# A change to a kernel

A Trainium2 kernel in raw Bass. Each change is traced through the code before it is run; then its result is given, and at the end why.

## The inputs

From the reference program:

~~~python
kernel_name = 'mk_vit_tower_d1_tok_img512_r4_fbbe28'
~~~

The reference program's inputs, by name, type and shape:

~~~text
x: float32 [8, 1, 128, 128]
L0_tok_W1_w: float32 [128, 256]
L0_tok_W1_b: float32 [128]
L0_tok_W1_sw: float32 [128, 256]
L0_tok_W1_sb: float32 [128]
L0_tok_W2_w: float32 [128, 256]
L0_tok_W2_b: float32 [128]
L0_tok_W2_sw: float32 [128, 256]
L0_tok_W2_sb: float32 [128]
L0_tok_W3_w: float32 [128, 128]
L0_tok_W3_b: float32 [128]
L0_tok_eps_in1: float32 [256]
L0_tok_eps_out1: float32 [128]
L0_tok_eps_in2: float32 [256]
L0_tok_eps_out2: float32 [128]
L0_attn_Wqkv: float32 [384, 128]
L0_attn_bqkv: float32 [384]
L0_attn_Wproj: float32 [128, 128]
L0_attn_bproj: float32 [128]
L0_ffn_ln_g: float32 [128]
L0_ffn_ln_b: float32 [128]
L0_ffn_wg_group: float32 [128, 4]
L0_ffn_wg_inner: float32 [4, 128, 8]
L0_ffn_W1: float32 [4, 8, 128, 512]
L0_ffn_b1: float32 [4, 8, 512]
L0_ffn_W2: float32 [4, 8, 512, 128]
L0_ffn_b2: float32 [4, 8, 128]
L0_ffn_gln_g: float32 [4, 128]
L0_ffn_gln_b: float32 [4, 128]
~~~

## The kernel

This version passes the check below. Parts that the changes do not touch are left out, as marked.

~~~python
from contextlib import ExitStack
import numpy as np
import concourse.bass as bass
from concourse import mybir
F32 = mybir.dt.float32
F16 = mybir.dt.float16
ALU = mybir.AluOpType
ACT = mybir.ActivationFunctionType
AX = mybir.AxisListType
P = 128
IMG, PIX, PATCH = 8, 128, 16
SIDE = PIX // PATCH
L = SIDE * SIDE
N = IMG * L
NC = N // P
FEAT = PATCH * PATCH
KF = FEAT // P
D = 128
HEADS = 8
HD = D // HEADS
G, E, H = 4, 8, 512
HC = H // P
SETS = G + 1
EPS = 1e-5
TINY = 2.0 ** -60
WCOLS = HC + 2 * H
WSPLIT = 4
AHEAD = 2
STEPS = E * HC
LAG = 6
OUT_LAG = 2
RING = 8
# ... lines 33 to 44 stand in the diff
        where[name] = slice(at, at + width)
        at += width
# ... lines 47 to 54 stand in the diff
MID_AT, MID_W = columns(MID_PARTS)
FFN_AT, FFN_W = columns(FFN_PARTS)
def vit_tower(nc, tok_in, x_in, mid_in, ffn_in, experts, out):
    ctx = ExitStack()
    with ctx:
        def sb(name, shape, dt=F32):
            return ctx.enter_context(nc.sbuf_tensor(name, shape, dt))
        def sem(name):
            return ctx.enter_context(nc.semaphore(name))
        bank = [ctx.enter_context(nc.psum_tensor(f"bank{i}", [P, 512], F32)) for i in range(8)]
        gates_dram = nc.dram_tensor("gates_t", [G * E, N], F32)
        tok = sb("tok", [P, TOK_W])
# ... lines 67 to 71 left out
        def md(name):
            return mid[:, MID_AT[name]]
# ... lines 74 to 89 left out
        gate_r = sb("gate_r", [P, N])
        gated = sb("gated", [P, N])
        pe_b3 = sb("pe_b3", [P, D])
        h0 = sb("h0", [P, NC, D])
        h0_bproj = sb("h0_bproj", [P, NC, D])
        stats = sb("stats", [P, NC, 6])
        mv = sb("mv", [P, NC, 2])
        small = sb("small", [P, 8, NC])
        xhat = sb("xhat", [P, NC, D])
        xhatT = sb("xhatT", [P, N])
# ... lines 100 to 106 stand in the diff
        probs_both = sb("probs_both", [P, 2, NC, HEADS * L])
        probs, probsT = probs_both[:, 0], probs_both[:, 1]
        h_lo_store = sb("h_lo_store", [P, NC, N])
        sum_log, sum_inv = gate_u, gate_r
        attnT = sb("attnT", [P, N])
        h1 = sb("h1", [P, NC, D])
        inp = sb("inp", [P, NC, D])
        zhat = sb("zhat", [P, NC, D])
        zhatT = sb("zhatT", [P, N])
        zT = sb("zT", [P, N])
# ... lines 117 to 124 left out
        first = sb("first", [P, NC, SETS, E])
        second = sb("second", [P, NC, SETS, E])
        gates = sb("gates", [P, NC, SETS, E])
        top = sb("top", [P, 8, NC * SETS])
        gatesT = sb("gatesT", [SETS * E, N])
        out_acc = sb("out_acc", [P, NC, D])
# ... lines 131 to 137 stand in the diff
        o_gated = sb("o_gated", [P, 2, N])
        moeT = sb("moeT", [P, G, N])
        moe_sumT = sb("moe_sumT", [P, N])
        y_stats = sb("y_stats", [P, NC, 6])
# ... lines 142 to 148 stand in the diff
        gates_stored, out_stored = sem("gates_stored"), sem("out_stored")
        dve_chain, act_chain, pool_chain = sem("dve_chain"), sem("act_chain"), sem("pool_chain")
        noise_ready, noise_root = sem("noise_ready"), sem("noise_root")
        weights_noisy = sem("weights_noisy")
        gate_mm, inner_mm = sem("gate_mm"), sem("inner_mm")
        cap_ready, u_ready = sem("cap_ready"), sem("u_ready")
        gate_copied, n_ready, m_ready = sem("gate_copied"), sem("n_ready"), sem("m_ready")
        denom_inverse, mn_ready = sem("denom_inverse"), sem("mn_ready")
        constants_set = sem("constants_set")
        gated_ready, h0_mm, h0_ready = sem("gated_ready"), sem("h0_mm"), sem("h0_ready")
        h0b_ready = sem("h0b_ready")
        var_ready, root_ready = sem("var_ready"), sem("root_ready")
        xhat_ready, xhatT_mm, xhatT_ready = sem("xhat_ready"), sem("xhatT_mm"), sem("xhatT_ready")
        qk_mm, v_mm = sem("qk_mm"), sem("v_mm")
        rot_ready, q_ready, k_ready = sem("rot_ready"), sem("q_ready"), sem("k_ready")
        k_heads_dve, k_heads_act, v_ready = sem("k_heads_dve"), sem("k_heads_act"), sem("v_ready")
        scores_mm, shifted_ready, probs_ready = sem("scores_mm"), sem("shifted_ready"), sem("probs_ready")
        sums_mm, sums_inverse = sem("sums_mm"), sem("sums_inverse")
        probsT_mm, probsT_ready = sem("probsT_mm"), sem("probsT_ready")
        attn_mm, attn_ready, proj_mm = sem("attn_mm"), sem("attn_ready"), sem("proj_mm")
# ... lines 169 to 173 left out
        logits_mm, gap_ready, gap_exp = sem("logits_mm"), sem("gap_ready"), sem("gap_exp")
        gates_ready, gatesT_mm, gatesT_ready = sem("gates_ready"), sem("gatesT_mm"), sem("gatesT_ready")
        b2_mm, moe_seeded, seed_out_mm = sem("b2_mm"), sem("moe_seeded"), sem("seed_out_mm")
        w_hi_ready, w_lo_ready = sem("w_hi_ready"), sem("w_lo_ready")
        up_done, relu_done = sem("up_done"), sem("relu_done")
        act_hi_done = sem("act_hi_done")
        hi_done, split_done, down_done = sem("hi_done"), sem("split_done"), sem("down_done")
# ... lines 181 to 184 left out
        ident = md("ident")
        def half_cols(half):
            return slice(half * N // 2, (half + 1) * N // 2)
        block = ctx.enter_context(nc.Block())
        def wide(ap, shape):
            return ap.to_broadcast(shape)
# ... lines 191 to 199 stand in the diff
            sync.dma_start(ffn[:], ffn_in).then_inc(ffn_landed, 16)
            for e in range(1, E):
                sync.dma_start(w_stage[:, e, :], experts[e]).then_inc(w_landed[e], 16)
# ... lines 203 to 205 left out
            for e in range(E):
                sync.dma_start(iw_rows[:, e, :], gates_dram[e:e + 1, :].to_broadcast([P, N])).then_inc(iw_landed[e], 16)
            with sync.Fori(1, G) as g:
                for e in range(E):
# ... lines 210 to 213 left out
                    sync.dma_start(w_stage[:, e, :], experts[bass.ds(expert, 1), :, :].squeeze(0)).then_inc(w_landed[e], 16)
                    sync.wait_ge(o_gated_ready, through)
                    sync.sem_inc(held, 1)
                    sync.dma_start(iw_rows[:, e, :], gates_dram[bass.ds(expert, 1), :].to_broadcast([P, N])).then_inc(iw_landed[e], 16)
            for e in range(AHEAD):
                sync.wait_ge(w_lo_ready, (G - 1) * E + e + 1)
                sync.wait_ge(relu_done, (G - 1) * STEPS + HC * (e + 1))
                sync.dma_start(w_stage[:, e, 0:HC], experts[e, :, 0:HC]).then_inc(w_landed[e], 16)
# ... lines 222 to 226 left out
        def _(pe):
            def keep_warm(n, spare):
                for _ in range(n):
                    nc.tensor.matmul(bank[spare][:], warm[:, 0:P], warm[:], start=True, stop=True)
            pe.wait_ge(constants_set, 1)
            keep_warm(WARM[0], 7)
            pe.wait_ge(x_landed, 16)
            wn = w_noisy[:].rearrange("p (k w h) -> p k w h", k=KF, w=2)
            for w, done in ((0, gate_mm), (1, inner_mm)):
                pe.wait_ge(weights_noisy, w + 1)
                for half in range(2):
                    for k in range(KF):
                        mm = nc.tensor.matmul(bank[2 * w + half][:, 0:N // 2], wn[:, k, w, :], patches[:, k, half_cols(half)],
                                              start=(k == 0), stop=(k == KF - 1))
                    mm.then_inc(done, 1)
            keep_warm(WARM[1], 7)
            pe.wait_ge(mid_landed, 16)
            for c in range(NC):
                pe.wait_ge(gated_ready, c // 2 + 1)
                nc.tensor.matmul(bank[4 + c // 2][:, c * P:(c + 1) * P], gated[:, c * P:(c + 1) * P], md("w3T"), start=True, stop=True).then_inc(h0_mm, 1)
            keep_warm(WARM[2], 0)
            for c in range(NC):
                pe.wait_ge(xhat_ready, c + 1)
                nc.tensor.transpose(bank[6 + c // 2][:, c * P:(c + 1) * P], xhat[:, c, :], ident).then_inc(xhatT_mm, 1)
            pe.wait_ge(xhatT_ready, 2)
            for i in range(4):
                w = mid[:, MID_AT["wqkvT"].start + i * D:MID_AT["wqkvT"].start + (i + 1) * D]
                nc.tensor.matmul(bank[4 + i][:], w, xhatT[:], start=True, stop=True).then_inc(qk_mm, 1)
            wv = mid[:, MID_AT["wqkvT"].start + 4 * D:MID_AT["wqkvT"].start + 5 * D]
# ... lines 256 to 275 stand in the diff
                if c < NC:
                    pe.wait_ge(probs_ready, c + 1)
                    for hp in range(4):
                        mm = nc.tensor.transpose(bank[PT_BANK[c]][:, hp * P:(hp + 1) * P], probs[:, c, hp * P:(hp + 1) * P], ident)
                    mm.then_inc(probsT_mm, 1)
                if c >= 1:
                    pe.wait_ge(probsT_ready, c)
                    for hp in range(4):
                        mm = nc.tensor.matmul(bank[SUM_BANK[(c - 1) // 2]][hp * 32:(hp + 1) * 32, (c - 1) * P:c * P], md("parmask")[:, hp * 32:(hp + 1) * 32],
                                              probsT[:, c - 1, hp * P:(hp + 1) * P], start=True, stop=True)
                    mm.then_inc(sums_mm, 1)
                    for half in range(2):
                        b = 2 * (c - 1) + half
                        for hp in range(4):
                            mm = nc.tensor.matmul(bank[ATTN_BANK[(c - 1) // 2]][hp * 32:(hp + 1) * 32, b * L:(b + 1) * L],
                                                  v_heads[:, b, hp * 32:(hp + 1) * 32],
# ... lines 292 to 300 stand in the diff
            def gate_logits():
                pe.wait_ge(wgi_lo_ready, 1)
                for c in range(NC):
                    cols = slice(c * P, (c + 1) * P)
# ... lines 305 to 309 left out
                for c in range(NC):
                    mm = nc.tensor.matmul(bank[6][:, c * G:(c + 1) * G], zhatT[:, c * P:(c + 1) * P], ff("wg"), start=True, stop=True)
                mm.then_inc(logits_mm, 1)
            def up(g, s):
                e, c = divmod(s, HC)
                if c == 0:
                    pe.wait_ge(w_hi_ready, g * E + (e + 1))
# ... lines 317 to 321 left out
                nc.tensor.matmul(bank[c][:], w_lo[:, e % WSPLIT, cols], z_hi[:], start=False, stop=True).then_inc(up_done, 1)
            def down(g, s):
                e, c = divmod(s, HC)
                pe.wait_ge(split_done, g * STEPS + (s + 1))
# ... lines 326 to 331 left out
                nc.tensor.matmul(o[:], w_lo[:, e % WSPLIT, cols], h_hi[:, e % 2, c, :], start=False, stop=(c == HC - 1)).then_inc(down_done, 1)
            def back(g):
                pe.wait_ge(o_summed, g * E)
                for c in range(NC):
                    nc.tensor.transpose(bank[6][:, c * P:(c + 1) * P], moe_sumT[:, c * P:(c + 1) * P], ident).then_inc(yT_mm, 1)
# ... lines 337 to 344 left out
            def gates_turn():
                pe.wait_ge(gates_ready, 1)
                for c in range(NC):
                    mm = nc.tensor.transpose(bank[7][0:SETS * E, c * P:(c + 1) * P], gates[:, c].rearrange("p s e -> p (s e)"), ident)
                mm.then_inc(gatesT_mm, 1)
# ... lines 350 to 355 left out
            def out_bias():
                pe.wait_ge(moe_seeded, G)
                for c in range(NC):
                    mm = nc.tensor.matmul(bank[7][:, c * P:(c + 1) * P], gatesT[:, c * P:(c + 1) * P],
                                          ffn[0:SETS * E, FFN_AT["gln_b"]], start=True, stop=True)
                mm.then_inc(seed_out_mm, 1)
            def group(g):
                for s in range(STEPS):
                    if isinstance(g, int):
# ... lines 365 to 367 left out
                        up(g, s)
                        if s == LOGITS_STEP:
# ... lines 370 to 376 stand in the diff
                        if s == SEED_STEP + 4 * G:
                            out_bias()
                    else:
                        up(g, s)
                        down(g, s - LAG)
# ... lines 382 to 390 left out
        def _(act):
            chain = [0]
            def link(ins):
                chain[0] += 1
                ins.then_inc(act_chain, 1)
                act.wait_ge(act_chain, chain[0])
            def root(src, tmp, dst, ready):
                link(nc.scalar.activation(tmp, src, ACT.Ln))
                nc.scalar.activation(dst, tmp, ACT.Exp, scale=-0.5).then_inc(ready, 1)
            def split_hi(e):
                nc.scalar.activation(w_hi[:, e % WSPLIT, :], w_stage[:, e, HC:], ACT.Copy).then_inc(w_hi_ready, 1)
# ... lines 402 to 405 left out
            nc.scalar.activation(noise_abs[:], noise_log[:], ACT.Exp, scale=-0.5).then_inc(noise_root, 1)
            def gate_exp(half):
                act.wait_ge(cap_ready, half + 1)
                nc.scalar.activation(gate_u[:, half_cols(half)], gate_cap[:, half_cols(half)], ACT.Exp).then_inc(u_ready, 1)
            def gate_copy(half):
                nc.scalar.activation(gate_in[:, half_cols(half)], bank[half][:, 0:N // 2], ACT.Identity, bias=b_noisy[:, 0:1]).then_inc(gate_copied, 1)
            def denominator(half):
                act.wait_ge(n_ready, half + 1)
                link(nc.scalar.activation(gate_cap[:, half_cols(half)], gate_n[:, half_cols(half)], ACT.Ln, bias=ln_bias[:, 1:2]))
                nc.scalar.activation(gate_r[:, half_cols(half)], gate_cap[:, half_cols(half)], ACT.Exp, scale=-1.0).then_inc(denom_inverse, 1)
            gate_exp(0)
            gate_copy(0)
            gate_exp(1)
# ... lines 419 to 425 stand in the diff
            nc.scalar.activation(wgi_hi[:], ff("wgi"), ACT.Copy).then_inc(wgi_hi_ready, 1)
            act.wait_ge(var_ready, 1)
            root(small[:, 0, :], small[:, 1, :], small[:, 2, :], root_ready)
# ... lines 429 to 436 stand in the diff
                act.wait_ge(probsT_mm, c + 1)
                nc.scalar.activation(probsT[:, c, :], bank[PT_BANK[c]][:], ACT.Copy).then_inc(probsT_ready, 1)
            def inverse_sums(half):
                cols = slice(half * N // 2, (half + 1) * N // 2)
                act.wait_ge(sums_mm, 2 * half + 2)
                link(nc.scalar.activation(sum_log[:, cols], bank[SUM_BANK[half]][:, cols], ACT.Ln))
                nc.scalar.activation(sum_inv[:, cols], sum_log[:, cols], ACT.Exp, scale=-1.0).then_inc(sums_inverse, 1)
            for c in range(NC):
                act.wait_ge(shifted_ready, c + 1)
                nc.scalar.activation(probs[:, c, :], shifted[:, c, :], ACT.Exp, scale=float(HD) ** -0.5).then_inc(probs_ready, 1)
# ... lines 447 to 453 left out
            for half in range(2):
                act.wait_ge(zT_ready, half + 1)
                nc.scalar.activation(z_hi[:, half_cols(half)], zT[:, half_cols(half)], ACT.Copy).then_inc(z_hi_ready, 1)
            for half in range(2):
                nc.scalar.activation(zhatT[:, half_cols(half)], bank[4 + half][:, half_cols(half)], ACT.Copy).then_inc(zhatT_ready, 1)
# ... lines 459 to 466 stand in the diff
                    act.wait_ge(y_var_ready, g)
                nc.scalar.activation(y_small[:, 1, :], y_small[:, 0, :], ACT.Ln).then_inc(y_root_ready, 1)
                act.wait_ge(y_root_ready, 2 * g - 1)
                nc.scalar.activation(y_small[:, 2, :], y_small[:, 1, :], ACT.Exp, scale=-0.5).then_inc(y_root_ready, 1)
# ... lines 471 to 480 stand in the diff
                        split_hi(n % E)
# ... lines 482 to 491 stand in the diff
            with act.Fori(1, G) as g:
                group(g)
            y_root(G)
        @block.gpsimd
        def _(pool):
            def split_lo(e):
                nc.gpsimd.tensor_tensor(w_lo[:, e % WSPLIT, :], w_stage[:, e, HC:], w_hi[:, e % WSPLIT, :], ALU.subtract).then_inc(w_lo_ready, 1)
# ... lines 499 to 502 left out
            pool.sem_inc(constants_set, 1)
            for half in range(2):
# ... lines 505 to 511 stand in the diff
            nc.gpsimd.tensor_tensor(wgi_lo[:], ff("wgi"), wgi_hi[:], ALU.subtract).then_inc(wgi_lo_ready, 1)
            pool.wait_ge(mid_landed, 16)
            pool.wait_ge(h0_ready, 2)
# ... lines 515 to 520 stand in the diff
                if isinstance(g, int):
                    g, e = g + e // E, e % E
                if isinstance(g, int) and g == 0 and e in (0, E - 1):
                    pool.wait_ge(moe_seeded, G if e else 1)
                pool.wait_ge(o_gated_ready, g * E + (e + 1))
                if not (isinstance(g, int) and g == 0 and e == 0):
                    pool.wait_ge(o_summed, g * E + e)
                if isinstance(g, int):
# ... lines 529 to 531 left out
                pool.sem_inc(held, 1)
                nc.gpsimd.tensor_tensor(moe_sumT[:] if e % E == E - 1 else acc, acc, o_gated[:, e % 2, :], ALU.add).then_inc(o_summed, 1)
            def group(g):
# ... lines 535 to 542 stand in the diff
            for e in range(-OUT_LAG, -1):
                sum_output(G, e)
        @block.vector
        def _(dve):
            chain = [0]
            def link(ins):
                chain[0] += 1
                ins.then_inc(dve_chain, 1)
                dve.wait_ge(dve_chain, chain[0])
            def newton(ve, y, t, out_):
                link(nc.vector.scalar_tensor_tensor(t, y, -0.5, y, ALU.mult, ALU.mult))
                link(nc.vector.tensor_tensor(t, t, ve, ALU.mult))
                link(nc.vector.scalar_tensor_tensor(out_, t, 1.5, y, ALU.add, ALU.mult))
            def variance():
                for c in range(NC):
# ... lines 558 to 564 stand in the diff
            f_in = noise_f[:, 0:KF * 2]
            f_out = noise_f[:, KF * 2:KF * 2 + 2]
# ... lines 567 to 572 stand in the diff
                    i = 2 * k + w
                    cols = slice(i * D, (i + 1) * D)
                    ins = nc.vector.scalar_tensor_tensor(w_noisy[:, cols], w_noise[:, cols], f_in[:, i:i + 1], tk("w")[:, cols], ALU.mult, ALU.add)
                ins.then_inc(weights_noisy, 1)
            link(nc.vector.tensor_tensor(b_noisy[:], tk("sb"), f_out, ALU.mult))
            link(nc.vector.tensor_tensor(b_noisy[:], b_noisy[:], tk("b"), ALU.add))
            dve.wait_ge(mid_landed, 16)
            link(nc.vector.tensor_tensor(pe_b3[:], md("pe"), md("b3"), ALU.add))
            for half in range(2):
                cols = half_cols(half)
                dve.wait_ge(gate_mm, half + 1)
                nc.vector.tensor_scalar(gate_cap[:, cols], bank[half][:, 0:N // 2], b_noisy[:, 0:1], 20.0, ALU.add, ALU.min).then_inc(cap_ready, 1)
            for half in range(2):
                cols = half_cols(half)
                dve.wait_ge(u_ready, half + 1)
                nc.vector.scalar_tensor_tensor(gate_n[:, cols], gate_u[:, cols], 2.0, gate_u[:, cols], ALU.add, ALU.mult).then_inc(n_ready, 1)
            def gate_inner(half):
# ... lines 590 to 593 left out
                nc.vector.scalar_tensor_tensor(gate_in_inner[:, cols], bank[2 + half][:, 0:N // 2], b_noisy[:, 1:2], gate_in[:, cols], ALU.add, ALU.mult).then_inc(m_ready, 1)
            gate_inner(0)
            refine = {}
            for step in range(4):
                for half in range(2):
# ... lines 599 to 601 left out
                    if step == 0:
                        dve.wait_ge(denom_inverse, half + 1)
                        ins = nc.vector.scalar_tensor_tensor(gate_u[:, cols], gate_n[:, cols], 2.0, gate_r[:, cols], ALU.add, ALU.mult)
                    if step == 1:
                        ins = nc.vector.scalar_tensor_tensor(gate_u[:, cols], gate_u[:, cols], 2.0, gate_r[:, cols], ALU.subtract, ALU.mult)
# ... lines 607 to 609 left out
                    if step < 2:
                        chain[0] += 1
                        ins.then_inc(dve_chain, 1)
# ... lines 613 to 616 left out
            for half in range(2):
                cs = slice(2 * half, 2 * half + 2)
                dve.wait_ge(h0_mm, 2 * half + 2)
                nc.vector.tensor_tensor(h0[:, cs], bank[4 + half][:].rearrange("p (c d) -> p c d", c=NC)[:, cs],
                                        pe_b3[:].unsqueeze(1).to_broadcast([P, 2, D]), ALU.add).then_inc(h0_ready, 1)
                dve.wait_ge(h0_ready, half + 1)
                for c in range(2 * half, 2 * half + 2):
                    ins = nc.vector.bn_stats(stats[:, c, :], h0[:, c, :])
# ... lines 625 to 628 left out
            for c in range(NC):
                nc.vector.tensor_scalar(xhat[:, c, :], h0[:, c, :], mv[:, c, 0:1], small[:, 6, c:c + 1], ALU.subtract, ALU.mult).then_inc(xhat_ready, 1)
            for n, (i, name, table) in enumerate([(0, "q", "cos"), (0, "qs", "sin"), (1, "k", "cos"), (1, "ks", "sin")]):
# ... lines 632 to 634 left out
                turned = (nc.vector.scalar_tensor_tensor(dst[:, i, :].rearrange("p (b l) -> p b l", b=IMG), bank[4 + src][:].rearrange("p (b l) -> p b l", b=IMG),
                                                    mid[:, MID_AT["bqkv"].start + src:MID_AT["bqkv"].start + src + 1],
                                                    md(table).unsqueeze(1).to_broadcast([P, IMG, L]), ALU.add, ALU.mult))
                if i == 0:
                    turned.then_inc(rot_ready, 1)
                elif table == "cos":
                    turned.then_inc(dve_chain, 1)
                    chain[0] += 1
                else:
# ... lines 644 to 650 stand in the diff
                dve.wait_ge(v_mm, i + 1)
                nc.vector.tensor_tensor(v_heads[:, 4 * i:4 * i + 4, :], bank[i][:].rearrange("p (b d) -> p b d", b=4),
                                        md("parmask").unsqueeze(1).to_broadcast([P, 4, D]), ALU.mult).then_inc(v_ready, 1)
            for c in range(NC):
                dve.wait_ge(scores_mm, c + 1)
                s3 = bank[2 + c][:].rearrange("p (h k) -> p h k", h=HEADS)
                link(nc.vector.tensor_reduce(row_max[:, c, :], s3, AX.X, ALU.max))
                nc.vector.tensor_tensor(shifted[:, c, :].rearrange("p (h k) -> p h k", h=HEADS), s3,
                                        wide(row_max[:, c, :].unsqueeze(2), [P, HEADS, L]), ALU.subtract).then_inc(shifted_ready, 1)
            for half in range(2):
                cols = slice(half * N // 2, (half + 1) * N // 2)
                dve.wait_ge(attn_mm, 2 * half + 2)
                dve.wait_ge(sums_inverse, half + 1)
                nc.vector.tensor_tensor(attnT[:, cols], bank[ATTN_BANK[half]][:, cols], sum_inv[:, cols], ALU.mult).then_inc(attn_ready, 1)
            dve.wait_ge(h0b_ready, 1)
# ... lines 666 to 672 stand in the diff
            variance()
            nc.vector.tensor_scalar(small[:, 1, :], mv[:, :, 1], 1.0 + EPS, EPS * EPS, ALU.mult, ALU.add).then_inc(var_ready, 1)
            dve.wait_ge(root_ready, 2)
            dve.wait_ge(var_ready, 3)
            newton(small[:, 0:2, :], small[:, 4:6, :], small[:, 2:4, :], small[:, 6:8, :])
            for c in range(NC):
                nc.vector.tensor_scalar(zhat[:, c, :], h1[:, c, :], mv[:, c, 0:1], small[:, 7, c:c + 1], ALU.subtract, ALU.mult).then_inc(zhat_ready, 1)
# ... lines 680 to 682 left out
            for half in range(2):
                cols = half_cols(half)
                dve.wait_ge(zT_mm, 2 * half + 2)
                nc.vector.tensor_scalar(zT[:, cols], bank[4 + half][:, cols], ff("ln_g"), ff("ln_b"), ALU.mult, ALU.add).then_inc(zT_ready, 1)
            for half in range(2):
                cols = half_cols(half)
                dve.wait_ge(z_hi_ready, half + 1)
                nc.vector.tensor_tensor(z_lo[:, cols], zT[:, cols], z_hi[:, cols], ALU.subtract).then_inc(z_lo_ready, 1)
# ... lines 691 to 709 left out
            nc.vector.tensor_tensor(top[:, 4, :], top[:, 2, :], top[:, 0, :], ALU.subtract).then_inc(gap_ready, 1)
# ... lines 711 to 714 left out
            dve.wait_ge(gap_exp, 1)
# ... lines 716 to 720 left out
            nc.vector.tensor_tensor(flat(gates), flat(first), flat(second), ALU.add).then_inc(gates_ready, 1)
            def seed(g):
                dve.wait_ge(b2_mm, g + 1)
                nc.vector.tensor_tensor(moeT[:, g, :], bank[6 + g % 2][:], zT[:], ALU.add).then_inc(moe_seeded, 1)
            def seed_out():
                dve.wait_ge(out_seeded, 1)
                dve.wait_ge(seed_out_mm, 1)
                link(nc.vector.tensor_tensor(out_acc[:], bank[7][:].rearrange("p (c d) -> p c d", c=NC), out_acc[:], ALU.add))
            def high(g, s):
                e, c = divmod(s, HC)
                dve.wait_ge(relu_done, g * STEPS + (s + 1))
                reuse(dve, down_done, g * STEPS + (s + 1 - 2 * HC))
# ... lines 733 to 743 stand in the diff
                dve.wait_ge(iw_landed[E - 1], G * 16)
                dve.wait_ge(o_summed, G * E - 2)
                for c in range(NC):
                    cols = slice(c * P, (c + 1) * P)
                    nc.vector.tensor_tensor(o_gated[:, (E - 1) % 2, cols], bank[4 + (E - 1) % 2][:, cols], iw_rows[:, E - 1, cols], ALU.mult).then_inc(last_gated, 1)
            def gate_output(g, e):
                dve.wait_ge(down_done, g * STEPS + HC * (e + 1))
                dve.wait_ge(iw_landed[e % E], g * 16 + (16 if e >= 0 else 0))
                reuse(dve, o_summed, g * E + (e - 1))
                nc.vector.tensor_tensor(o_gated[:, e % 2, :], bank[4 + e % 2][:], iw_rows[:, e % E, :], ALU.mult).then_inc(o_gated_ready, 1)
            def y_chunk(g, c):
                return bank[c][:, 0:P] if isinstance(g, int) else bank[6][:, c * P:(c + 1) * P]
# ... lines 756 to 762 stand in the diff
            def y_out(g, part):
                if part == 0:
                    for c in range(NC):
                        dve.wait_ge(yT_mm, (g - 1) * NC + (c + 1) if isinstance(g, int) else g * NC)
                        ins = nc.vector.bn_stats(y_stats[:, c, :], y_chunk(g, c))
                    y_link(ins, g, 0)
                if part == 1:
                    dve.sem_inc(held, 1)
                    for c in range(NC):
                        ins = nc.vector.bn_aggr(y_mv[:, c, :], y_stats[:, c, :])
                    y_link(ins, g, 1)
                    nc.vector.tensor_scalar(y_small[:, 0, :], y_mv[:, :, 1], EPS, None, ALU.add).then_inc(y_var_ready, 1)
                if part == 2:
                    for c in range(NC):
# ... lines 777 to 780 left out
                        ins = nc.vector.scalar_tensor_tensor(y_gain[:, c, :], y_chunk(g, c), y_mv[:, c, 0:1], gain, ALU.subtract, ALU.mult)
                    y_link(ins, g, 2)
                if part == 3:
# ... lines 784 to 788 left out
                    if isinstance(g, int):
# ... lines 790 to 793 left out
                if part == 4:
                    for c in range(NC):
                        ins = nc.vector.scalar_tensor_tensor(out_acc[:, c, :], y_gain[:, c, :], y_small[:, 5, c:c + 1], out_acc[:, c, :], ALU.mult, ALU.add)
                        if isinstance(g, int) and c < NC - 1:
                            ins.then_inc(out_ready, 1)
# ... lines 799 to 811 stand in the diff
                    if not isinstance(g, int) and s in Y_AT:
                        y_out(g, Y_AT[s])
# ... lines 814 to 821 left out
def shape_tables():
    pos = np.arange(L, dtype=np.float32)[:, None]
    div = np.exp(np.arange(0, D, 2, dtype=np.float32) * np.float32(-np.log(10000.0) / D)).astype(np.float32)
    ang = (pos * div).astype(np.float32)
    pe = np.stack([np.sin(ang), np.cos(ang)], axis=-1).reshape(L, D).astype(np.float32)
    freqs = (1.0 / np.float32(10000.0) ** (np.arange(0, HD, 2, dtype=np.float32) / HD)).astype(np.float32)
    turn = np.outer(np.arange(L, dtype=np.float32), freqs).astype(np.float32)
    dim = np.arange(D) % HD
# ... lines 830 to 836 stand in the diff
            "parmask": parmask, "order": order, "ident": np.eye(P, dtype=np.float32)}
def kernel(**inputs):
    import concourse.bacc as bacc
    from concourse.bass_utils import run_bass_kernel_spmd
    a = {k: np.asarray(v) for k, v in inputs.items()}
    t = shape_tables()
    def rows(v):
        return np.broadcast_to(v.reshape(1, -1), (P, v.size))
    def pack(parts, values):
        return np.ascontiguousarray(np.concatenate([values[n].reshape(P, w) for n, w in parts], axis=1))
# ... lines 847 to 849 left out
    tok = {
        "noise_in": np.stack([a["L0_tok_eps_in1"], a["L0_tok_eps_in2"]]).reshape(2, KF, P).transpose(2, 1, 0),
        "noise_out": np.stack([a["L0_tok_eps_out1"], a["L0_tok_eps_out2"]], axis=1),
        "noise_row": rows(np.stack([a["L0_tok_eps_out1"], a["L0_tok_eps_out2"]])),
        "b": np.stack([a["L0_tok_W1_b"], a["L0_tok_W2_b"]], axis=1),
        "sb": np.stack([a["L0_tok_W1_sb"], a["L0_tok_W2_sb"]], axis=1),
# ... lines 856 to 858 left out
    swap = np.arange(D) ^ 1
    wq, wk, wv = a["L0_attn_Wqkv"].reshape(3, D, D)
    bq, bk, bv = a["L0_attn_bqkv"].reshape(3, D)
# ... lines 862 to 868 stand in the diff
    b2 = np.zeros((P, G, D), np.float32)
    for g in range(G):
        b2[g * E:(g + 1) * E, g] = a["L0_ffn_b2"][g]
    gln_b = np.zeros((P, D), np.float32)
    gln_b[G * E:G * E + G] = a["L0_ffn_gln_b"]
    ffn = {
        "wg": a["L0_ffn_wg_group"], "wgi": a["L0_ffn_wg_inner"].transpose(1, 0, 2), "ln_g": a["L0_ffn_ln_g"],
        "ln_b": a["L0_ffn_ln_b"], "order": t["order"], "gln_g": rows(a["L0_ffn_gln_g"]), "gln_b": gln_b, "b2": b2,
# ... lines 877 to 889 left out
~~~

## The check

Each version is built for the chip and then run in the instruction-level simulator with its race detector on. The run must end, and the outputs must be finite and agree with the reference within bounds. A version can fail by a data race, a semaphore race, a deadlock, NaN or inf, wrong values, a read of memory that it has not written, or a refusal by the build. The simulator fills memory that was never written with NaN and refuses most reads of bytes that still belong to an earlier tile. The race detector takes semaphore waits and drains, with what follows from them, as order. Queue order serves between TensorE's matmuls and transposes, except in the row-tile case below; on another engine it does not order a compute instruction's write after an earlier compute instruction's read, whatever the distance. It also counts as data races, when nothing orders them, two engines on one PSUM bank and 32-partition quadrant, reads included; two matmuls from different row tiles of one tiling mode into one bank and quadrant; and two Pool instructions in which different Q7 cores both read or both write the same 16 partitions, the cores being counted from each operand's start partition. A wait on an engine's compute instruction covers its earlier compute instructions. Most reads of SBUF or PSUM bytes last written under another tensor's name are refused, padding included.

## Change 1, to the kernel above

~~~diff
--- before.py
+++ after.py
@@ -33,12 +33,16 @@
 ACT_HIGH = (0, 2)
 BACK_STEP = 9
 Y_ROOT_STEP = 18
-DVE_HEADS = 5
-SEED_STEP = LAG + 2
-LOGITS_STEP = 1
-WARM = (20, 0, 0, 0, 0)
+MASKS, DVE_MASKS = HEADS // 2, 2
+EARLY = 6
+GATES_STEP = 8
+SEED_STEP = 10
+LOGITS_STEP = 0
+GAP_STEP = 4
+WARM = (10, 8, 8, 0, 10)
 PT_BANK = [6, 7, 0, 1]
 ATTN_BANK, SUM_BANK = [2, 4], [3, 5]
+PROJ_BANK = [6, 6, 7, 7]
 def columns(parts):
     at, where = 0, {}
     for name, width in parts:
@@ -47,8 +51,8 @@
     return where, at
 TOK_PARTS = [("noise_in", KF * 2), ("noise_out", 2), ("noise_row", 2 * D), ("b", 2), ("sb", 2), ("w", KF * 2 * D),
              ("sw", KF * 2 * D)]
-MID_PARTS = [("w3T", D), ("b3", D), ("pe", D), ("ident", D), ("wqkvT", 5 * D), ("bqkv", 4), ("bv_row", D), ("ones", L),
-             ("cos", L), ("sin", L), ("headmask", HEADS), ("parmask", D), ("wprojT", D), ("bproj", D)]
+MID_PARTS = [("w3T", D), ("b3", D), ("pe", D), ("ident", D), ("wqkvT", 5 * D), ("bqkv", 4), ("bv_cols", P),
+             ("cos", L), ("sin", L), ("headmask", HEADS // 2), ("parmask", D), ("wprojT", D), ("bproj", D)]
 FFN_PARTS = [("wg", G), ("wgi", G * E), ("ln_g", 1), ("ln_b", 1), ("order", E), ("gln_g", G * D), ("gln_b", D),
              ("b2", G * D)]
 TOK_AT, TOK_W = columns(TOK_PARTS)
@@ -100,7 +104,8 @@
         rot_a = sb("rot_a", [P, 2, N])
         rot_b = sb("rot_b", [P, 2, N])
         qkT = sb("qkT", [P, 2, N])
-        k_heads = sb("k_heads", [P, IMG, HEADS, L])
+        iw_rows = sb("iw_rows", [P, E, N])
+        k_heads = iw_rows[:].rearrange("p e n -> p (e n)")[:, 0:IMG * MASKS * L].rearrange("p (b h k) -> p b h k", b=IMG, h=MASKS)
         v_heads = sb("v_heads", [P, IMG, D])
         row_max = sb("row_max", [P, NC, HEADS])
         shifted = sb("shifted", [P, NC, HEADS * L])
@@ -131,7 +136,6 @@
         w_stage = sb("w_stage", [P, E, WCOLS])
         w_hi = sb("w_hi", [P, WSPLIT, 2 * H], F16)
         w_lo = sb("w_lo", [P, WSPLIT, 2 * H], F16)
-        iw_rows = k_heads[:].rearrange("p b h k -> p (b h k)").rearrange("p (e n) -> p e n", e=E)
         relu = probs_both[:].rearrange("p t c n -> p (t c) n")
         h_hi = shifted[:].rearrange("p c n -> p (c n)").bitcast(F16).rearrange("p (t c n) -> p t c n", t=2, c=HC)
         h_lo = h_lo_store[:].rearrange("p c n -> p (c n)").bitcast(F16).rearrange("p (t c n) -> p t c n", t=2, c=HC)
@@ -142,7 +146,7 @@
         y_mv = sb("y_mv", [P, NC, 2])
         y_small = sb("y_small", [P, 6, NC])
         y_gain = sb("y_gain", [P, NC, D])
-        x_landed = sem("x_landed")
+        x_landed, noise_landed = sem("x_landed"), sem("noise_landed")
         tok_landed, mid_landed, ffn_landed = sem("tok_landed"), sem("mid_landed"), sem("ffn_landed")
         w_landed = [sem(f"w_landed{i}") for i in range(E)]
         iw_landed = [sem(f"iw_landed{i}") for i in range(E)]
@@ -191,9 +195,18 @@
         def reuse(eng, signal, count):
             if not isinstance(count, int) or count > 0:
                 eng.wait_ge(signal, count)
+        def high_made(eng, g, s):
+            e, c = divmod(s, HC)
+            others = [x for x in range(HC) if x not in ACT_HIGH]
+            if c in ACT_HIGH:
+                eng.wait_ge(act_hi_done, g * (E * len(ACT_HIGH)) + (e * len(ACT_HIGH) + ACT_HIGH.index(c) + 1))
+            else:
+                eng.wait_ge(hi_done, g * (E * len(others)) + (e * len(others) + others.index(c) + 1))
         @block.sync
         def _(sync):
-            sync.dma_start(tok[:], tok_in).then_inc(tok_landed, 16)
+            first = TOK_AT["w"].start
+            sync.dma_start(tok[:, 0:first], tok_in[:, 0:first]).then_inc(noise_landed, 16)
+            sync.dma_start(tok[:, first:], tok_in[:, first:]).then_inc(tok_landed, 16)
             sync.dma_start(patches[:], x_in).then_inc(x_landed, 16)
             sync.dma_start(mid[:], mid_in).then_inc(mid_landed, 16)
             sync.dma_start(w_stage[:, 0, :], experts[0]).then_inc(w_landed[0], 16)
@@ -256,20 +269,21 @@
             for b in range(IMG):
                 for half in range(2):
                     v = bank[b // 4][half * L:(half + 1) * L, (b % 4) * D:(b % 4 + 1) * D]
-                    nc.tensor.matmul(v, xhatT[:, b * L:(b + 1) * L], wv, start=True, stop=False)
-                    mm = nc.tensor.matmul(v, md("ones")[0:1], md("bv_row")[0:1], start=False, stop=True)
+                    mm = nc.tensor.matmul(v, xhatT[:, b * L:(b + 1) * L], wv, start=True, stop=True)
                 if b % 4 == 3:
                     mm.then_inc(v_mm, 1)
             keep_warm(WARM[3], 2)
             pe.wait_ge(q_ready, 1)
-            pe.wait_ge(k_heads_dve, DVE_HEADS)
-            pe.wait_ge(k_heads_act, HEADS - DVE_HEADS)
+            pe.wait_ge(k_heads_dve, DVE_MASKS)
+            pe.wait_ge(k_heads_act, MASKS - DVE_MASKS)
             pe.wait_ge(h0_ready, 2)
             for c in range(NC):
                 for half in range(2):
                     b = 2 * c + half
-                    mm = nc.tensor.matmul(bank[2 + c][half * L:(half + 1) * L, :], qkT[:, 0, b * L:(b + 1) * L],
-                                          k_heads[:, b].rearrange("p h k -> p (h k)"), start=True, stop=True)
+                    for i in range(2):
+                        rows = slice(i * D // 2, (i + 1) * D // 2)
+                        mm = nc.tensor.matmul(bank[2 + c][half * L:(half + 1) * L, i * MASKS * L:(i + 1) * MASKS * L], qkT[rows, 0, b * L:(b + 1) * L],
+                                              k_heads[rows, b].rearrange("p h k -> p (h k)"), start=True, stop=True)
                 mm.then_inc(scores_mm, 1)
             pe.wait_ge(v_ready, 2)
             for c in range(NC + 1):
@@ -292,9 +306,11 @@
                                                   probsT[:, c - 1, hp * P + half * L:hp * P + (half + 1) * L], start=True, stop=True)
                     mm.then_inc(attn_mm, 1)
             for c in range(NC):
+                nc.tensor.matmul(bank[PROJ_BANK[c]][:, c * P:(c + 1) * P], md("bv_cols"), md("wprojT"), start=True, stop=False)
+            for c in range(NC):
                 pe.wait_ge(attn_ready, c // 2 + 1)
-                nc.tensor.matmul(bank[SUM_BANK[c // 2]][:, c * P:(c + 1) * P], attnT[:, c * P:(c + 1) * P], md("wprojT"), start=True, stop=True).then_inc(proj_mm, 1)
-            keep_warm(WARM[4], 7)
+                nc.tensor.matmul(bank[PROJ_BANK[c]][:, c * P:(c + 1) * P], attnT[:, c * P:(c + 1) * P], md("wprojT"), start=False, stop=True).then_inc(proj_mm, 1)
+            keep_warm(WARM[4], 0)
             for c in range(NC):
                 pe.wait_ge(zhat_ready, c + 1)
                 nc.tensor.transpose(bank[4 + c // 2][:, c * P:(c + 1) * P], zhat[:, c, :], ident).then_inc(zT_mm, 1)
@@ -370,7 +386,7 @@
                             gate_logits()
                         if s >= LAG:
                             down(g, s - LAG)
-                        if s == LAG:
+                        if s == GATES_STEP:
                             gates_turn()
                         if SEED_STEP <= s < SEED_STEP + 4 * G and (s - SEED_STEP) % 4 == 0:
                             moe_bias((s - SEED_STEP) // 4)
@@ -419,7 +435,7 @@
             gate_copy(1)
             denominator(0)
             denominator(1)
-            for e in range(AHEAD):
+            for e in range(2):
                 act.wait_ge(w_landed[e], 16)
                 split_hi(e)
             act.wait_ge(ffn_landed, 16)
@@ -429,8 +445,11 @@
             for half in range(2):
                 act.wait_ge(xhatT_mm, 2 * half + 2)
                 nc.scalar.activation(xhatT[:, half_cols(half)], bank[6 + half][:, half_cols(half)], ACT.Copy).then_inc(xhatT_ready, 1)
+            for e in range(2, WSPLIT):
+                act.wait_ge(w_landed[e], 16)
+                split_hi(e)
             act.wait_ge(k_ready, 1)
-            for h in range(DVE_HEADS, HEADS):
+            for h in range(DVE_MASKS, MASKS):
                 nc.scalar.activation(k_heads[:, :, h, :], qkT[:, 1, :].rearrange("p (b l) -> p b l", b=IMG), ACT.Copy,
                                      scale=mid[:, MID_AT["headmask"].start + h:MID_AT["headmask"].start + h + 1]).then_inc(k_heads_act, 1)
             def turned_out(c):
@@ -459,8 +478,6 @@
             act.wait_ge(shift_ready, 1)
             for c in range(NC):
                 nc.scalar.activation(inp[:, c, :], h1[:, c, :], ACT.Identity, scale=small[:, 6, c:c + 1], bias=small[:, 2, c:c + 1]).then_inc(inp_ready, 1)
-            act.wait_ge(gap_ready, 1)
-            nc.scalar.activation(top[:, 5, :], top[:, 4, :], ACT.Exp).then_inc(gap_exp, 1)
             def y_root(g):
                 act.wait_ge(y_var_ready, g)
                 if isinstance(g, int):
@@ -471,10 +488,10 @@
             def group(g):
                 for s in range(STEPS):
                     e, c = divmod(s, HC)
-                    if isinstance(g, int) and s == LAG + 1:
+                    if isinstance(g, int) and s == GATES_STEP + 1:
                         act.wait_ge(gatesT_mm, 1)
                         nc.scalar.activation(gatesT[:], bank[7][0:SETS * E, :], ACT.Copy).then_inc(gatesT_ready, 1)
-                    if c == HC - 1:
+                    if c == HC - 1 and (not isinstance(g, int) or e + AHEAD >= WSPLIT):
                         n = e + AHEAD
                         act.wait_ge(w_landed[n % E], g * 16 + 16 * (1 + n // E))
                         reuse(act, down_done, g * STEPS + HC * (n - WSPLIT + 1))
@@ -482,10 +499,14 @@
                     act.wait_ge(up_done, g * STEPS + (s + 1))
                     reuse(act, split_done, g * STEPS + (s + 1 - RING))
                     nc.scalar.activation(relu[:, s % RING, :], bank[c][:], ACT.Relu, bias=w_stage[:, e, c:c + 1]).then_inc(relu_done, 1)
-                    if c in ACT_HIGH:
+                    early = isinstance(g, int) and s < EARLY
+                    if c in ACT_HIGH or early:
                         reuse(act, down_done, g * STEPS + (s + 1 - 2 * HC))
                         act.wait_ge(relu_done, g * STEPS + (s + 1))
-                        nc.scalar.activation(h_hi[:, e % 2, c, :], relu[:, s % RING, :], ACT.Copy).then_inc(act_hi_done, 1)
+                        nc.scalar.activation(h_hi[:, e % 2, c, :], relu[:, s % RING, :], ACT.Copy).then_inc(act_hi_done if c in ACT_HIGH else hi_done, 1)
+                    if isinstance(g, int) and s == GAP_STEP:
+                        act.wait_ge(gap_ready, 1)
+                        nc.scalar.activation(top[:, 5, :], top[:, 4, :], ACT.Exp).then_inc(gap_exp, 1)
                     if s == Y_ROOT_STEP and not isinstance(g, int):
                         y_root(g)
             group(0)
@@ -505,7 +526,7 @@
                 cols = half_cols(half)
                 pool.wait_ge(m_ready, half + 1)
                 nc.gpsimd.tensor_tensor(gate_in_inner[:, cols], gate_in_inner[:, cols], gate_n[:, cols], ALU.mult).then_inc(mn_ready, 1)
-            for e in range(AHEAD):
+            for e in range(2):
                 pool.wait_ge(w_hi_ready, e + 1)
                 split_lo(e)
             pool.wait_ge(wgi_hi_ready, 1)
@@ -515,6 +536,12 @@
             nc.gpsimd.tensor_tensor(h0_bproj[:], h0[:], md("bproj").unsqueeze(1).to_broadcast([P, NC, D]), ALU.add).then_inc(h0b_ready, 1)
             pool.wait_ge(rot_ready, 2)
             nc.gpsimd.tensor_tensor(qkT[:, 0, :], rot_a[:, 0, :], rot_b[:, 0, :], ALU.add).then_inc(q_ready, 1)
+            for e in range(2, WSPLIT):
+                pool.wait_ge(w_hi_ready, e + 1)
+                split_lo(e)
+            for s in range(EARLY):
+                high_made(pool, 0, s)
+                nc.gpsimd.tensor_tensor(h_lo[:, s // HC % 2, s % HC, :], relu[:, s % RING, :], h_hi[:, s // HC % 2, s % HC, :], ALU.subtract).then_inc(split_done, 1)
             pool.wait_ge(inp_ready, NC)
             nc.gpsimd.tensor_tensor(out_acc[:], h1[:], inp[:], ALU.add).then_inc(out_seeded, 1)
             def sum_output(g, e):
@@ -535,8 +562,9 @@
                 for e in range(E):
                     if not isinstance(g, int) or e >= OUT_LAG:
                         sum_output(g, e - OUT_LAG)
-                    pool.wait_ge(w_hi_ready, g * E + (e + AHEAD + 1))
-                    split_lo((e + AHEAD) % E)
+                    if not isinstance(g, int) or e + AHEAD >= WSPLIT:
+                        pool.wait_ge(w_hi_ready, g * E + (e + AHEAD + 1))
+                        split_lo((e + AHEAD) % E)
             group(0)
             with pool.Fori(1, G) as g:
                 group(g)
@@ -558,7 +586,7 @@
                     ins = nc.vector.bn_aggr(mv[:, c, :], stats[:, c, :])
                 link(ins)
                 nc.vector.tensor_scalar(small[:, 0, :], mv[:, :, 1], EPS, None, ALU.add).then_inc(var_ready, 1)
-            dve.wait_ge(tok_landed, 16)
+            dve.wait_ge(noise_landed, 16)
             nc.vector.scalar_tensor_tensor(noise_abs[:], tok[:, 0:NOISE], -1.0, tok[:, 0:NOISE], ALU.mult, ALU.max).then_inc(noise_ready, 1)
             dve.wait_ge(noise_root, 1)
             link(nc.vector.tensor_tensor(noise_f[:], tok[:, 0:NOISE], noise_abs[:], ALU.mult))
@@ -567,6 +595,7 @@
             f_row = noise_f[:, KF * 2 + 2:NOISE].rearrange("p (w n) -> p w n", w=2)
             w_noise4 = w_noise[:].rearrange("p (k w n) -> p k w n", k=KF, w=2)
             sw4 = tk("sw").rearrange("p (k w n) -> p k w n", k=KF, w=2)
+            dve.wait_ge(tok_landed, 16)
             for w in range(2):
                 link(nc.vector.tensor_tensor(w_noise4[:, :, w, :], sw4[:, :, w, :], f_row[:, w, :].unsqueeze(1).to_broadcast([P, KF, D]), ALU.mult))
                 for k in range(KF):
@@ -644,7 +673,7 @@
                     link(turned)
                     nc.vector.tensor_tensor(qkT[:, i, :], rot_a[:, i, :], rot_b[:, i, :], ALU.add).then_inc(k_ready, 1)
                     dve.wait_ge(k_ready, 1)
-                    for h in range(DVE_HEADS):
+                    for h in range(DVE_MASKS):
                         nc.vector.tensor_scalar(k_heads[:, :, h, :], qkT[:, 1, :].rearrange("p (b l) -> p b l", b=IMG),
                                                 mid[:, MID_AT["headmask"].start + h:MID_AT["headmask"].start + h + 1], None, ALU.mult).then_inc(k_heads_dve, 1)
             for i in range(2):
@@ -666,7 +695,7 @@
             for half in range(2):
                 cs = slice(2 * half, 2 * half + 2)
                 dve.wait_ge(proj_mm, 2 * half + 2)
-                link(nc.vector.tensor_tensor(h1[:, cs], bank[SUM_BANK[half]][:].rearrange("p (c d) -> p c d", c=NC)[:, cs], h0_bproj[:, cs], ALU.add))
+                link(nc.vector.tensor_tensor(h1[:, cs], bank[PROJ_BANK[2 * half]][:].rearrange("p (c d) -> p c d", c=NC)[:, cs], h0_bproj[:, cs], ALU.add))
                 for c in range(2 * half, 2 * half + 2):
                     ins = nc.vector.bn_stats(stats[:, c, :], h1[:, c, :])
             link(ins)
@@ -733,11 +762,7 @@
                 nc.vector.tensor_copy(h_hi[:, e % 2, c, :], relu[:, s % RING, :]).then_inc(hi_done, 1)
             def low(g, s):
                 e, c = divmod(s, HC)
-                own = HC - len(ACT_HIGH)
-                if c in ACT_HIGH:
-                    dve.wait_ge(act_hi_done, g * (E * len(ACT_HIGH)) + (e * len(ACT_HIGH) + sorted(ACT_HIGH).index(c) + 1))
-                else:
-                    dve.wait_ge(hi_done, g * (E * own) + (e * own + [x for x in range(HC) if x not in ACT_HIGH].index(c) + 1))
+                high_made(dve, g, s)
                 nc.vector.tensor_tensor(h_lo[:, e % 2, c, :], relu[:, s % RING, :], h_hi[:, e % 2, c, :], ALU.subtract).then_inc(split_done, 1)
             def gate_last():
                 dve.wait_ge(down_done, G * STEPS)
@@ -756,7 +781,7 @@
             YLINKS = 8
             Y_PARTS = 5
             Y_AT = {12: 0, 16: 1, 20: 2, 24: 3, 28: 4}
-            SEED_AT = {8: 0, 12: 1, 16: 2, 20: 3}
+            SEED_AT = {12: 0, 16: 1, 20: 2, 24: 3}
             def y_link(ins, g, n):
                 ins.then_inc(yT_read, 1)
                 dve.wait_ge(yT_read, g * YLINKS + (n + 1 - YLINKS))
@@ -799,13 +824,17 @@
                     y_link(ins, g, 7)
             def group(g):
                 for s in range(STEPS):
+                    if isinstance(g, int) and s < EARLY:
+                        continue
+                    if isinstance(g, int) and s == EARLY:
+                        dve.wait_ge(split_done, EARLY)
                     if s % HC not in ACT_HIGH:
                         high(g, s)
                     low(g, s)
                     if isinstance(g, int):
                         if s in SEED_AT:
                             seed(SEED_AT[s])
-                        if s == 24:
+                        if s == 28:
                             seed_out()
                     if s % HC == 2 and (s >= 2 * HC or not isinstance(g, int)):
                         gate_output(g, s // HC - 2)
@@ -830,7 +859,7 @@
     cos = np.cos(turn)[:, dim // 2].T.astype(np.float32)
     sin = (np.sin(turn)[:, dim // 2].T * np.where(dim % 2 == 0, -1.0, 1.0)[:, None]).astype(np.float32)
     p = np.arange(P)
-    headmask = (p[:, None] // HD == np.arange(HEADS)[None, :]).astype(np.float32)
+    headmask = (p[:, None] // HD % MASKS == np.arange(MASKS)[None, :]).astype(np.float32)
     parmask = (p[:, None] // L == (np.arange(D)[None, :] // HD) % 2).astype(np.float32)
     order = np.tile(np.arange(E, 0, -1, dtype=np.float32), (P, 1))
     return {"pe": np.concatenate([pe] * (P // L)), "cos": cos, "sin": sin, "headmask": headmask,
@@ -862,7 +891,7 @@
     mid = {
         "w3T": a["L0_tok_W3_w"].T, "b3": rows(a["L0_tok_W3_b"]), "pe": t["pe"], "ident": t["ident"],
         "wqkvT": np.concatenate([wq.T, wq[swap].T, wk.T, wk[swap].T, wv.T], axis=1),
-        "bqkv": np.stack([bq, bq[swap], bk, bk[swap]], axis=1), "bv_row": rows(bv), "ones": np.ones((P, L), np.float32),
+        "bqkv": np.stack([bq, bq[swap], bk, bk[swap]], axis=1), "bv_cols": np.broadcast_to(bv.reshape(-1, 1), (D, P)),
         "cos": t["cos"], "sin": t["sin"], "headmask": t["headmask"], "parmask": t["parmask"],
         "wprojT": a["L0_attn_Wproj"].T, "bproj": rows(a["L0_attn_bproj"]),
     }
~~~

### Trace

1. The hunks, in order.
- Constants: MASKS=4, DVE_MASKS=2, EARLY=6, GATES_STEP=8, SEED_STEP=10, LOGITS_STEP=0, GAP_STEP=4, new WARM counts, PROJ_BANK=[6,6,7,7].
- Columns of `mid`: `bv_row` and `ones` go, `bv_cols` comes, headmask narrows to 4.
- `iw_rows` becomes the owner (E*N = 4096 floats); `k_heads` is a view of its first 8*4*64 = 2048.
- New semaphore `noise_landed`; `tok` loads in two DMAs. New helper `high_made`.
- PE: V loses its bias matmul; scores become two K=64 matmuls per image into bank 2+c; projection is seeded with `bv_cols` and moves to banks 6/7; the last warm-up uses bank 0; gates_turn is later.
- ACT: w_hi for e=2,3 early; k_heads masks 2,3; early h_hi for s<6; gap exp at step 4.
- Pool: w_lo for e=2,3 early; h_lo and split_done for s<6.
- DVE: waits noise_landed, then tok_landed; 2 masks; h1 from PROJ_BANK; skips s<6; seeds later.
- Host: headmask modulo 4, `bv_cols`.

2. Token loads. `tok[:, 0:first]` covers noise_in through sb; DVE's first reads are `tok[:, 0:NOISE]` after noise_landed. `tk("w")` and `tk("sw")` lie in the second piece, and `dve.wait_ge(tok_landed, 16)` stands before the loop that reads them. Each DMA has its own semaphore. Closed.

3. Size and names. Before, k_heads was 8*8*64 = 4096 floats per partition; now iw_rows is 4096, so space is unchanged. Both views belong to `iw_rows`, so no read crosses a tensor name. The masked writes `k_heads[:, :, h, :]` cover h=0,1 on DVE and 2,3 on ACT; PE waits `k_heads_dve` ≥ 2 and `k_heads_act` ≥ 2, which match the increments. The iw_rows DMAs come much later, after gates are stored.

4. Score arithmetic. headmask is `p // 16 % 4 == h`. On rows 0..63, mask h keeps head h; on rows 64..127 it keeps head h+4. With i=0 the output columns 0..255 hold heads 0..3, with i=1 columns 256..511 hold heads 4..7. Each contraction over 64 rows gives the right scores, so the values fit.

5. Score placement. Is each pair of matmuls ordered? For c=0, half=0: i=0 takes `qkT[0:64, 0, 0:64]` and `k_heads[0:64, 0]`, output `bank[2][0:64, 0:256]`. i=1 takes rows 64..127, output `bank[2][0:64, 256:512]`. Both have K=64 and M=64, hence the same tiling mode, but row tiles 0 and 64. Both write bank 2, quadrants 0 and 1. Disjoint columns do not separate them: the Trainium skill's PSUM page says different row tiles may not access one PSUM bank at the same time, that software must keep them apart, and that two such writes to one bank and quadrant raise a collision.

6. Can a wait intervene? Within `for i in range(2)` there is no wait; the only increment is `mm.then_inc(scores_mm, 1)` after both halves. The waits before the c loop precede all of them. Queue order serves on TensorE except across row tiles, so nothing orders the pair. The same holds for half=1 (partitions 64..127) and for banks 3, 4 and 5. This is a data race on every schedule.

7. Does the old code contain the same pattern? Its score matmuls used all 128 rows. Its V bias used one row after a 128-row matmul, a different tiling mode, not two row tiles of one mode. So the new pattern is new exposure.

8. Projection seeds. Seeds for c=0..3 are issued first, each `start=True`, then the accumulating matmuls with `start=False`. Seed c=0 writes bank 6 columns 0..127. Seed c=1 with start=True clears the written-bits of the whole bank 6 on all four quadrants. Then attn matmul c=0 finds clear bits and overwrites: the V-bias term is lost for chunk 0, and likewise chunk 2 in bank 7. Chunks 1 and 3 keep it. By the PSUM page's rule the values on the chip are wrong wherever bv is nonzero; the inputs' biases are not printed. This is a second fault, later in the program.

9. Bank reuse elsewhere. Banks 6 and 7 held transposes read by ACT; PE waited probsT_ready up to 4, which covers them. Warm-up in bank 0 follows the same waits. The WARM[2] run in bank 0 follows `gated_ready`, downstream of the gate's reads of that bank as far as the printed lines show.

10. Early steps. Could they deadlock? ACT at s=0..5 makes relu and h_hi; Pool waits act_hi_done 1,2,3 for s=0,2,4 and hi_done 1,2,3 for s=1,3,5. ACT at s=4 then waits gap_ready, which DVE gives after the logits PE issues at step 0. PE's down(0,0) at s=6 needs split_done 1, from Pool, which does not wait on DVE there. DVE waits split_done 6 before s=6. No cycle in the printed lines.

11. Shared counters. hi_done gets 3 from ACT, then DVE's first increment at s=7, after its wait `split_done` ≥ 6, which follows Pool's reads of all early h_hi. split_done likewise passes from Pool to DVE behind that wait. The order holds.

12. Weight splits: w_hi_ready reaches 4 before group 0; the next is at e=2, with count 5, and Pool's wait there is e+3 = 5. The counts agree. Seeds: moe_bias at PE steps 10, 14, 18, 22 and DVE seeds at 12, 16, 20, 24; PE step 22 needs split_done 17 only. out_bias at 26 needs seed 3 at DVE step 24, while PE at 25 needs split_done 20. No stall.

13. Weighing. The certain fault met first is the unordered pair of score matmuls from row tiles 0 and 64 in banks 2..5. The lost bias seed comes later. The forecast is a data race.

Verdict before the run: it fails with a data race (chance of passing: 3 in 100).

### Result

The version failed with a data race.

~~~text
PsumBankConflict: PSUM bank conflict (core 0): PE WRITE(bank2) and the earlier PE WRITE(bank2) both use PSUM bank 2, partitions 0-31, and nothing orders them: the earlier instruction is PE instruction #63 and engine PE is only synchronized with PE instructions through #46. PSUM collision: two Tensor Engine matmuls from different row tiles (stationary operands at SBUF partitions 0 and 64, tiling mode 64x64) write the same PSUM bank quadrant (partitions 0-63 and 0-63) without ordering. The PE array runs different row tiles of one tiling mode concurrently; on trn2 this is NRT error 1004 (PSUM_COLLISION) at 4 or more fp32 columns per matmul and silently wrong sums at 1-2 columns.
Prior Instruction I-334 :  PE Matmult wait:S[h0_ready]>=2 out=[dt.float32@bank2_set:[[512, 64], [1, 256]]] in=[dt.float32@iw_rows_set:[[4096, 64], [1, 256]], dt.float32@qkT_set:[[1024, 64], [1, 64]]] start_tensor_calc=True stop_tensor_calc=True tile_size=(64, 64) tile_position=(0, 0) 
Current Instruction I-335 :  PE Matmult out=[dt.float32@bank2_set+256:[[512, 64], [1, 256]]] in=[dt.float32@iw_rows_set+262144:[[4096, 64], [1, 256]], dt.float32@qkT_set+65536:[[1024, 64], [1, 64]]] start_tensor_calc=True stop_tensor_calc=True tile_size=(64, 64) tile_position=(64, 0) 
~~~

## Trying a fix

Steps 5 and 6 hold: I-334 and I-335 are the c=0, half=0 pair, row tiles 0 and 64, in bank2. One PE wait between the row tiles, across all chunks, supplies the order. Step 8's bank-wide clear also needs mending: each seed must directly precede its projection.

~~~diff
--- before.py
+++ after.py
@@ -168,4 +168,5 @@
         k_heads_dve, k_heads_act, v_ready = sem("k_heads_dve"), sem("k_heads_act"), sem("v_ready")
         scores_mm, shifted_ready, probs_ready = sem("scores_mm"), sem("shifted_ready"), sem("probs_ready")
+        low_scores = sem("low_scores")
         sums_mm, sums_inverse = sem("sums_mm"), sem("sums_inverse")
         probsT_mm, probsT_ready = sem("probsT_mm"), sem("probsT_ready")
@@ -278,12 +279,16 @@
             pe.wait_ge(k_heads_act, MASKS - DVE_MASKS)
             pe.wait_ge(h0_ready, 2)
-            for c in range(NC):
-                for half in range(2):
-                    b = 2 * c + half
-                    for i in range(2):
-                        rows = slice(i * D // 2, (i + 1) * D // 2)
+            for i in range(2):
+                rows = slice(i * D // 2, (i + 1) * D // 2)
+                for c in range(NC):
+                    for half in range(2):
+                        b = 2 * c + half
                         mm = nc.tensor.matmul(bank[2 + c][half * L:(half + 1) * L, i * MASKS * L:(i + 1) * MASKS * L], qkT[rows, 0, b * L:(b + 1) * L],
                                               k_heads[rows, b].rearrange("p h k -> p (h k)"), start=True, stop=True)
-                mm.then_inc(scores_mm, 1)
+                    if i == 1:
+                        mm.then_inc(scores_mm, 1)
+                if i == 0:
+                    mm.then_inc(low_scores, 1)
+                    pe.wait_ge(low_scores, 1)
             pe.wait_ge(v_ready, 2)
             for c in range(NC + 1):
@@ -308,5 +313,4 @@
             for c in range(NC):
                 nc.tensor.matmul(bank[PROJ_BANK[c]][:, c * P:(c + 1) * P], md("bv_cols"), md("wprojT"), start=True, stop=False)
-            for c in range(NC):
                 pe.wait_ge(attn_ready, c // 2 + 1)
                 nc.tensor.matmul(bank[PROJ_BANK[c]][:, c * P:(c + 1) * P], attnT[:, c * P:(c + 1) * P], md("wprojT"), start=False, stop=True).then_inc(proj_mm, 1)
~~~

The wait on low_scores covers all eight matmuls of row tile 0 before any of row tile 64 starts. scores_mm still rises once per chunk, so DVE keeps its counts. The second start=True clears bits, not data, and nothing accumulates onto the scores. Each bias seed is now consumed before the next one clears its bank. The risks are one more semaphore and a fault among the later steps or left-out lines that the early stop hid. Chance of passing: 80 in 100.

The patched version passed the check.

The run confirms the wait on `low_scores` as a cure; the patched version was not run on a chip. It gives up any overlap of the two row tiles. The seed hunk had no run of its own, so the lost bias is not proven by it. The sentence before the patch, "each seed must directly precede its projection", is too strict: by the PSUM page, `start=True` only on each bank's first seed would also keep the bias on the chip.

## Why change 1 failed

The deciding rule is that different row tiles of one tiling mode may not write one bank and quadrant unordered; the check and the Trainium skill's PSUM page give it. Before the change one score matmul per image contracted all 128 partitions, so the scores had no second row tile. A chip would be harmed too: the page measures error 1004 at 4 or more fp32 columns, and each matmul here writes 256 (not run on a chip).

The trace in hindsight. The forecast of a data race was right. Steps 5 and 6 decided it, and they hold.

Step 8's second fault is real by the PSUM page, but no run showed it: the failing run stopped before the projection, and the patched version mends it together with the first fault.

Step 3's timing of the `iw_rows` DMAs and step 9's link from `gated_ready` back to the gate's reads rest on left-out lines. The failing run had already passed the `WARM[2]` matmuls without a report. The patched version ran to the end, so the check found no race in those DMAs and no stall in the early steps, which agrees with steps 10 to 12.

To carry over. When a matmul is split over partition halves of its operands, list each piece's row tile, bank and quadrants: pieces from different row tiles of one tiling mode need different banks or quadrants, or a wait or drain between them, even when their columns are disjoint. When accumulation groups are open at the same time, also check that no later `start=True` falls in a bank and quadrant where an earlier group is still open.
